# A change to a kernel

A Trainium2 kernel in Tile for eight cores. Each change is traced through the code before it is run; then its result is given, and at the end why.

## The inputs

From the reference program:

~~~python
kernel_name = 'mk_cond_seq_d2_seqx_r2_1871d7'
~~~

The reference program's inputs, by name, type and shape, before any split over the cores:

~~~text
x: bfloat16 [8, 512, 576]
cond_1152: bfloat16 [8, 576]
L0_cond_W_qkv: bfloat16 [576, 1728]
L0_cond_b_qkv: bfloat16 [1728]
L0_cond_W_proj: bfloat16 [576, 576]
L0_cond_b_proj: bfloat16 [576]
L0_cond_W_fc1: bfloat16 [576, 2304]
L0_cond_b_fc1: bfloat16 [2304]
L0_cond_W_fc2: bfloat16 [2304, 576]
L0_cond_b_fc2: bfloat16 [576]
L0_cond_W_ada: bfloat16 [576, 3456]
L0_cond_b_ada: bfloat16 [3456]
L1_cond_P: bfloat16 [576, 64]
L1_cond_W: bfloat16 [2016, 576]
L1_cond_b: bfloat16 [2016]
~~~

## The kernel

This version passes the check below. Parts that the changes do not touch are left out, as marked.

~~~python
import numpy as np
import concourse.bass as bass
from concourse import mybir
from concourse.libnrt import (
    PhysicalAddress,
    get_dma_mask_from_physical,
    logical_to_physical_core_id,
)
BF = mybir.dt.bfloat16
F32 = mybir.dt.float32
U32 = mybir.dt.uint32
ALU = mybir.AluOpType
ACT = mybir.ActivationFunctionType
L, C, H, D, FF, R = 512, 576, 16, 36, 2304, 64
NV = 2016
EPS = 1e-6
def input_shard_spec():
    return {
        "x": (("core_a", "core_b", "hbm"), None, None),
        "L1_cond_W": (("core_a", "core_b", "hbm"), None),
        "L1_cond_b": (("core_a", "core_b", "hbm"),),
    }
def _kw(j):
    return 128 if j < 4 else 64
def _kb(j):
    return 128 if j < 4 else 65
def kernel(tc, ins, outs):
    nc = tc.nc
    V, S, G, T = nc.vector, nc.scalar, nc.gpsimd, nc.tensor
    x, c = ins["x"], ins["cond_1152"]
    out = outs[0]
    eye = np.eye(128, dtype=np.float32)
    iu = np.triu(np.ones((64, 64), np.float32), 1)
    consts = np.zeros((128, 256), np.float32)
    consts[:, :128] = eye
    consts[:64, 128:192] = iu
    consts[:64, 192:256] = iu + 0.5 * np.eye(64)
    consts_d = nc.inline_tensor(consts.astype(mybir.dt.np(BF)), "consts_f")
    offs = np.array([[64 + b * NV + i * 63 - i * (i - 1) // 2 - i - 1 for b in range(8)] for i in range(64)], np.uint32)
    offs_d = nc.inline_tensor(offs, "offs_c")
    TAGS = {"hT": "a", "x3T": "a", "Wqkv": "h", "W2": "h", "W1": "i", "gath2": "i", "qkd": "j", "gath0": "j",
            "WadaA": "k", "gath1": "k", "xh": "l", "xh2": "l", "WLT": "lt", "mrow": "lt", "x3": "b", "oT": "b", "ob": "o2", "va": "o2"}
    ET = mybir.EngineType
    with (
        tc.sbuf_pool(name="w", bufs=1) as wp,
        tc.sbuf_pool(name="s2", bufs=2) as s2,
        tc.sbuf_pool(name="qr", bufs=2) as qp,
        tc.psum_pool(name="pa", bufs=2) as pa,
        tc.psum_pool(name="pb", bufs=1) as pb,
        tc.psum_pool(name="pm", bufs=3) as pmm,
        tc.tile_pool(name="dr", bufs=1, space=bass.MemoryType.DRAM) as dp,
    ):
        def wt(shape, dt, name):
            return wp.tile(shape, dt, name=name, tag=TAGS.get(name, name))
        def halves(ap):
            return ap.rearrange("p (n c) -> p n c", n=2)
        region = tc.manual_schedule(engines={ET.PE, ET.Activation, ET.DVE, ET.Pool})
        region.__enter__()
        region_sp = tc.manual_schedule(engines={ET.SP})
        region_sp.__enter__()
        xt = wt([128, 4, C], BF, "xt")
        call = wt([8, C], BF, "call")
        conb = wt([128, 256], BF, "conb")
        con = wt([128, 256], F32, "con")
        off_a = wt([64, 8], U32, "off_a")
        off_s = wt([64, 1], U32, "off_s")
        WadaA = wt([128, 5, 2 * C], BF, "WadaA")
        WadaS = wt([128, 5, 288], BF, "WadaS")
        Wqkv = wt([128, 5, 3 * C], BF, "Wqkv")
        Wpr = wt([128, 5, C], BF, "Wpr")
        b2b = wt([128, C], BF, "b2b")
        P = wt([128, 5, R], BF, "P")
        WL = wt([126, 2, C], BF, "WL")
        WLT = wt([128, 5, 252], BF, "WLT")
        def load_w(t, w, b, c0, c1, o, eng):
            n = c1 - c0
            eng.dma_start(out=t[:, 0:4, o:o + n], in_=w[0:512, c0:c1].rearrange("(k p) c -> p k c", p=128))
            eng.dma_start(out=t[0:64, 4, o:o + n], in_=w[512:576, c0:c1])
            eng.dma_start(out=t[64:65, 4, o:o + n], in_=b[c0:c1].rearrange("(o c) -> o c", o=1))
        wada, bada = ins["L0_cond_W_ada"], ins["L0_cond_b_ada"]
        wqkv, bqkv = ins["L0_cond_W_qkv"], ins["L0_cond_b_qkv"]
        Pd = ins["L1_cond_P"]
        nc.sync.dma_start(out=conb[:], in_=consts_d[:, :])
        for t0, t1 in ((0, 1), (1, 2), (2, 4)):
            nc.sync.dma_start(out=xt[:, t0:t1, :], in_=x[0, 128 * t0:128 * t1, :].rearrange("(t p) c -> p t c", p=128))
            if t0 == 0:
                nc.sync.dma_start(out=call[:], in_=c[:, :])
        for k in range(0, 4, 2):
            nc.sync.dma_start(out=WadaA[:, k:k + 2, :], in_=wada[k * 128:(k + 2) * 128, 0:2 * C].rearrange("(k p) c -> p k c", p=128))
        nc.sync.dma_start(out=WadaA[0:64, 4, :], in_=wada[512:576, 0:2 * C])
        nc.sync.dma_start(out=WadaA[64:65, 4, :], in_=bada[0:2 * C].rearrange("(o c) -> o c", o=1))
        load_w(Wqkv, wqkv, bqkv, 0, C, 0, nc.sync)
        load_w(Wqkv, wqkv, bqkv, C, 2 * C, C, nc.sync)
        pid_sp = nc.sync.partition_id()
        cs_ = bass.ds(pid_sp * 288 + 2 * C, 288)
        nc.sync.dma_start(out=WadaS[:, 0:4, :], in_=wada[0:512, cs_].rearrange("(k p) c -> p k c", p=128))
        nc.sync.dma_start(out=WadaS[0:64, 4, :], in_=wada[512:576, cs_])
        nc.sync.dma_start(out=WadaS[64:65, 4, :], in_=bada.rearrange("(o c) -> o c", o=1)[:, cs_])
        nc.sync.dma_start(out=WL[:], in_=ins["L1_cond_W"].rearrange("(t p) c -> p t c", p=126))
        nc.sync.dma_start(out=WLT[64:65, 4, :], in_=ins["L1_cond_b"].rearrange("(o c) -> o c", o=1))
        load_w(Wqkv, wqkv, bqkv, 2 * C, 3 * C, 2 * C, nc.sync)
        nc.sync.dma_start(out=off_a[:], in_=offs_d[:, :])
        ones_b = wt([128, 128], BF, "ones_b")
        G.memset(ones_b[:], 1.0)
# ... lines 105 to 112 left out
        def pad(name, n=1, bufs=2, dt=F32):
            if name not in pads:
                pads[name] = [0, []]
                for b in range(bufs):
                    t = wp.tile([128, n, 128], dt, name="%s_%d" % (name, b))
                    G.memset(t[:], 0.0)
                    pads[name][1].append(t)
            e = pads[name]
            e[0] += 1
            return e[1][e[0] % len(e[1])]
        for nm, n, bufs, dt in (("Gram", 1, 1, F32), ("Gramh", 1, 1, BF), ("Wh", 2, 2, BF), ("t1h", 1, 1, BF), ("cth", 1, 1, BF)):
            pad(nm, n, bufs, dt)
        PT = wt([128, 640], F32, "PT")
# ... lines 126 to 130 left out
        pcol = pb.tile([128, 5, 8], F32, name="pcol", tag="qr")
        V.memset(pcol[:, 4, :], 0.0)
        def dummy(n):
            for _ in range(n):
                wrm = pmm.tile([128, 512], F32, name="wrm", tag="mm")
                T.matmul(wrm[:, 0:256], lhsT=ones_b[:], rhs=ones_b[:, None, :].broadcast_to([128, 2, 128]), start=True, stop=True)
        CP = 640
        st = wt([128, 8, 2, 6], F32, "st")
        mv = wt([128, 8, 2], F32, "mv")
        rs = wt([128, 8], F32, "rs")
        def ln_stats(src, t0, nt, sl):
            for t in range(t0, t0 + nt):
                for g in range(2):
                    V.bn_stats(st[:, sl + t, g, :], src[:, t, g * 288:(g + 1) * 288])
                V.bn_aggr(mv[:, sl + t, :], st[:, sl + t, :, :])
                V.tensor_scalar(rs[:, sl + t:sl + t + 1], mv[:, sl + t, 1:2], EPS, None, ALU.add)
        def ln_rs(t0, nt, sl):
            a, b = sl + t0, sl + t0 + nt
            G.tensor_tensor(rs[:, a:b], rs[:, a:b], mhalf[:, 0:nt], ALU.pow)
        sm = wt([128, 8, 3], F32, "sm")
        def ln_stats_act(src, t, nt, sl):
            jka = s2.tile([128, C], BF, name="jka", bufs=1)
            i = sl + t
            S.activation(jka[:], src[:, t, :], ACT.Copy, accum_out=sm[:, i, 0:1])
            S.activation(sm[:, i, 1:2], sm[:, i, 0:1], ACT.Copy, scale=-1.0 / C)
            S.activation(jka[:], src[:, t, :], ACT.Square, bias=sm[:, i, 1:2], accum_out=sm[:, i, 2:3])
            S.activation(rs[:, i:i + 1], sm[:, i, 2:3], ACT.Copy, scale=1.0 / C, bias=EPS)
            S.activation(mv[:, i, 0:1], sm[:, i, 0:1], ACT.Copy, scale=1.0 / C)
        def ln_norm(dst, src, t0, nt, sl):
            for t in range(t0, t0 + nt):
                V.tensor_scalar(dst[:, t, :], src[:, t, :], mv[:, sl + t, 0:1], rs[:, sl + t:sl + t + 1], ALU.subtract, ALU.mult)
        ada = wt([128, 6, 5], F32, "ada")
        def mod_T(dst, src, t0, nt, s_sc, s_sh, j):
            w = _kw(j)
            pt = pmm.tile([128, L], BF, name="ptr", tag="mm")
            for t in range(nt):
                T.transpose(pt[0:w, t * 128:(t + 1) * 128], src[:, t0 + t, j * 128:j * 128 + w], idb)
            d_ = dst[0:w, j, t0 * 128:(t0 + nt) * 128]
            def evac(on_act):
                if on_act:
                    S.activation(d_, pt[0:w, 0:nt * 128], ACT.Identity, scale=ada[0:w, s_sc, j:j + 1], bias=ada[0:w, s_sh, j:j + 1])
                else:
                    V.tensor_scalar(d_, pt[0:w, 0:nt * 128], ada[0:w, s_sc, j:j + 1], ada[0:w, s_sh, j:j + 1], ALU.mult, ALU.add)
            return evac
        idb = conb[:, 0:128]
        idf = con[:, 0:128]
        id64 = con[0:64, 0:64]
        mSU = con[0:64, 128:192]
        mN = con[0:64, 192:256]
        xh = wt([128, 4, C], BF, "xh")
        def q(t, i=0):
            return t[0:64, i, 0:64]
        def mmq(out, lt, li, rt, ri):
            T.matmul(out, lhsT=lt[:, li, :], rhs=rt[:, ri, 0:64], start=True, stop=True)
        def psq(name, n=1):
            return pb.tile([128, n, 64], F32, name=name, tag="qr")
        U = wt([128, 5, 128], BF, "U")
        UT = wt([64, C], BF, "UT")
        UTs = wt([128, C], BF, "UTs")
        Gf = wt([128, C], BF, "Gf")
        Ar = wt([64, 64], F32, "Ar")
        jk = wt([64, 64], F32, "jk")
        gok = wt([128, 2], F32, "gok")
        G.memset(gok[:], 0.0)
        def qr_steps(NH=3, NF=2, NSW=9, NSH=5, LS=4):
# ... lines 196 to 206 left out
            pt = pb.tile([64, 640], BF, name="ppt", tag="qr")
# ... lines 208 to 247 left out
            put = pb.tile([128, 640], BF, name="put", tag="qr")
# ... lines 249 to 251 left out
            VV = Q1
# ... lines 253 to 255 left out
            for it in range(NSW + 1):
                sg = qp.tile([64, 1], F32, name="sg")
# ... lines 258 to 264 left out
                u = qp.tile([64, 1], F32, name="u")
# ... lines 266 to 276 left out
                d = qp.tile([64, 1], F32, name="d")
                V.tensor_tensor_reduce(out=jk[:], in0=pv2[0:64, 0], in1=id64, scale=-1.0, scalar=d0[:], op0=ALU.mult, op1=ALU.add, accum_out=d[:])
                VV = qp.tile([64, 2, 64], F32, name="VV")
# ... lines 280 to 283 left out
            EF = pad("Wb")
            N2 = pad("Us")
            SC = 2.0 ** -LS
            V.scalar_tensor_tensor(q(Au), Ar[:], SC, mSU, ALU.mult, ALU.mult)
            yield 1.2
            pAT = pb.tile([128, 128], F32, name="pAT", tag="qr")
# ... lines 290 to 324 left out
            for it in range(LS):
# ... lines 326 to 330 left out
                EF = E2
# ... lines 332 to 334 left out
            for n in range(2):
                cs = slice(n * 288, (n + 1) * 288)
                pg = pb.tile([128, 512], F32, name="pg", tag="qr")
# ... lines 338 to 342 left out
        def qr(n=1):
            for _ in range(n):
                due[:] = [0.0, next(qr_it, None) or 0.7]
        def tick(us):
            due[0] += us
            if due[0] >= due[1]:
                qr()
# ... lines 350 to 378 left out
        ptrs = [pa.tile([128, 4, 512], BF, name="ptr4", tag="ss"), pa.tile([128, 4, 512], BF, name="ptr4", tag="ss")]
        def x_tr(t):
            for j in range(5):
                w = _kw(j)
                T.transpose(ptrs[j % 2][0:w, j // 2, t * 128:(t + 1) * 128], xh[:, t, j * 128:j * 128 + w], idb)
        pda = pmm.tile([128, 2, 5], F32, name="pada", tag="mm")
        def pada(k):
            for s_ in range(2):
                for j in range(5):
                    w = _kw(j)
                    T.matmul(pda[0:w, s_, j:j + 1], lhsT=WadaA[0:_kb(k), k, s_ * C + j * 128:s_ * C + j * 128 + w],
                             rhs=scT[0:_kb(k), k:k + 1], start=False, stop=False)
        T.matmul(pda[:].rearrange("p s j -> p (s j)"), lhsT=ones_b[:], rhs=zb[:], start=True, stop=False)
        x_tr(0)
        x_tr(1)
# ... lines 394 to 400 left out
        pada(4)
        T.matmul(pda[:].rearrange("p s j -> p (s j)"), lhsT=ones_b[:], rhs=zb[:], start=False, stop=True)
        dummy(5)
        V.tensor_copy(ada[:, 0, :], pda[:, 0, :])
        V.tensor_scalar(ada[:, 1, :], pda[:, 1, :], 1.0, None, ALU.add)
        for j in range(5):
            w = _kw(j)
            if j % 2:
                S.activation(hT[0:w, j, :], ptrs[1][0:w, j // 2, :], ACT.Identity, scale=ada[0:w, 1, j:j + 1], bias=ada[0:w, 0, j:j + 1])
            else:
                V.tensor_scalar(hT[0:w, j, :], ptrs[0][0:w, j // 2, :], ada[0:w, 1, j:j + 1], ada[0:w, 0, j:j + 1], ALU.mult, ALU.add)
        for nm, n, bufs in (("Wb", 2, 2), ("t1", 1, 1), ("ct", 1, 1)):
            pad(nm, n, bufs)
# ... lines 414 to 416 left out
        def qk_chunk(m, on_act):
            pq = pmm.tile([128, L], F32, name="pq", tag="mm")
            for k in range(5):
                T.matmul(pq[:], lhsT=Wqkv[0:_kb(k), k, m * 128:(m + 1) * 128], rhs=hT[0:_kb(k), k, :], start=(k == 0), stop=(k == 4))
                tick(0.3)
            if on_act:
                S.activation(qkd[:, m, :], pq[:], ACT.Copy)
            else:
                V.tensor_copy(qkd[:, m, :], pq[:])
            for sec in range(2):
                for h in range(H):
                    r0 = sec * C + 36 * h
                    a, b = max(r0, m * 128), min(r0 + 36, (m + 1) * 128)
                    if a < b:
                        p = 64 * (h % 2) + a - r0
                        eng = nc.sync if nonlocal_nd[0] % 3 else nc.gpsimd
                        nonlocal_nd[0] += 1
                        eng.dma_start(out=qkp[sec][p:p + b - a, h // 2, :], in_=qkd[a - m * 128:b - m * 128, m, :])
        nonlocal_nd = [0]
        va = wt([128, 4, H, 37], BF, "va")
        o = wt([128, 4, CP], BF, "o")
        def v_tile(t, n):
            pv = pmm.tile([128, 512], F32, name="pv", tag="mm")
            for k in range(5):
                T.matmul(pv[:, 0:288], lhsT=hT[0:_kb(k), k, t * 128:(t + 1) * 128],
                         rhs=Wqkv[0:_kb(k), k, 2 * C + n * 288:2 * C + (n + 1) * 288], start=(k == 0), stop=(k == 4))
            tick(0.7)
            V.tensor_copy(va[:, t, 8 * n:8 * n + 8, 0:36], pv[:, 0:288].rearrange("p (h d) -> p h d", d=36))
        qT, kT = qkp
        HQ = 256
# ... lines 447 to 449 left out
        def scores(u):
            hf, hp = divmod(u, 8)
            q0 = hf * HQ
            pT = s2.tile([128, 2, 2, 2, HQ], BF, name="pT", bufs=5)
            pTs[u] = pT
            for kk in range(2):
                ps = pa.tile([128, 2, 2, HQ], F32, name="ps", tag="ss")
                for i in range(2):
                    kt = 2 * kk + i
                    for e in range(2):
                        T.matmul(ps[:, e, i, :], lhsT=kT[64 * e:64 * e + 36, hp, kt * 128:(kt + 1) * 128],
                                 rhs=qT[64 * e:64 * e + 36, hp, q0:q0 + HQ], start=True, stop=True)
                S.activation(pT[:, kk], ps[:], ACT.Exp, scale=1.0 / 6.0)
            tick(0.6)
        def values(u, tk=True):
            hf, hp = divmod(u, 8)
            pT = pTs.pop(u)
            po = pmm.tile([128, 2, 2, 37], F32, name="po", tag="mm")
            for qt in range(2):
                for e in range(2):
                    for kt in range(4):
                        T.matmul(po[:, qt, e, :], lhsT=pT[:, kt // 2, e, kt % 2, qt * 128:(qt + 1) * 128],
                                 rhs=va[:, kt, 2 * hp + e, :], start=(kt == 0), stop=(kt == 3))
            if tk:
                tick(0.4)
# ... lines 475 to 480 left out
        vd = dp.tile([64 + 8 * NV + 64, 1], F32, name="vd")
        ad = dp.tile([8, 8, 288], BF, name="ad")
# ... lines 483 to 487 left out
        def slice_w():
            for j0, j1 in ((0, 3), (3, 5)):
                pwl = pmm.tile([128, 3, 252], BF, name="pwl", tag="mm")
                for j in range(j0, j1):
                    for t in range(2):
                        T.transpose(pwl[0:_kw(j), j - j0, t * 126:(t + 1) * 126], WL[:, t, j * 128:j * 128 + _kw(j)], idb[0:126, 0:126])
                if j0 == 0:
                    V.tensor_copy(WLT[:, 0:3, :], pwl[:])
                else:
                    V.tensor_copy(WLT[:, 3, :], pwl[:, 0, :])
                    V.tensor_copy(WLT[0:64, 4, :], pwl[0:64, 1, :])
        def slice_a():
            pas = pmm.tile([8, 288], F32, name="pas", tag="mm")
            for k in range(5):
                T.matmul(pas[:], lhsT=scP[0:_kb(k), k, 0, :], rhs=WadaS[0:_kb(k), k, :], start=(k == 0), stop=(k == 4))
            V.tensor_copy(amy[:], pas[:])
        def slice_v():
            pvl = pmm.tile([128, 2, 16], F32, name="pvl", tag="mm")
            for t in range(2):
                for k in range(5):
                    T.matmul(pvl[0:126, t, :], lhsT=WLT[0:_kb(k), k, t * 126:(t + 1) * 126], rhs=scP[0:_kb(k), k, :, :], start=(k == 0), stop=(k == 4))
            vlo = wt([126, 2, 8], F32, "vlo")
            V.tensor_copy(vlo[:], pvl[0:126, :, 8:16])
            vsum = wt([126, 2, 8], F32, "vsum")
            V.tensor_tensor(vsum[:], pvl[0:126, :, 0:8], vlo[:], ALU.add)
            return vsum
        def slice_v2(vsum):
            pvt = pmm.tile([8, 256], F32, name="pvt", tag="mm")
            for t in range(2):
                T.transpose(pvt[:, t * 128:t * 128 + 126], vsum[:, t, :], idf[0:126, 0:126])
            V.tensor_copy(vmy[:].rearrange("p (t f) -> p t f", t=2), pvt[:].rearrange("p (t f) -> p t f", t=2)[:, :, 0:126])
            G.memset(zz[:], 0.0)
            nc.sync.dma_start(out=vd[0:64, :].rearrange("n o -> o n"), in_=zz[:])
            nc.sync.dma_start(out=vd[64 + 8 * NV:, :].rearrange("n o -> o n"), in_=zz[:])
            S.activation(off_s[:], off_a[:, bass.ds(pid, 1)], ACT.Copy)
            cvc = tc.collective(replica_groups=[list(range(8))], shared_outs=[vbody, ad[:]], sems=2)
            cv = cvc.__enter__()
            na = cv.remote_dma_broadcast_einops(ad[:], amy[:], remote_sem=cv.sems[1], repeat="R p f -> S p R f")
            nv = cv.remote_dma_broadcast_einops(vbody, vmy[:], remote_sem=cv.sems[0], repeat="R p f -> S p R f")
            def done():
                cv.wait_inc(cv.sems[1], na, acquire=[ad[:]])
                cv.wait_inc(cv.sems[0], nv, acquire=[vbody])
                cvc.__exit__(None, None, None)
            cv_done.append(done)
        cv_done = []
        def rows_in():
            cv_done[0]()
            mrow = wt([1, 2 * C], BF, "mrow")
            mrow_.append(mrow)
            adr = ad[bass.ds(pid_sp, 1), :, :].rearrange("b r f -> b (r f)")
            nc.sync.dma_start(out=mrow[:], in_=adr[:, C:3 * C])
            nc.sync.dma_start(out=ga[:], in_=adr[:, 0:C].broadcast_to([128, C]))
            nc.sync.dma_start(out=gm[:], in_=adr[:, 3 * C:4 * C].broadcast_to([128, C]))
            nc.sync.dma_start(out=b2b[:], in_=ins["L0_cond_b_fc2"].rearrange("(o c) -> o c", o=1).broadcast_to([128, C]))
            G.indirect_dma_start(out=Ar[:], out_offset=None, in_=vd[:, :],
                                 in_offset=bass.IndirectOffsetOnAxis(ap=off_s[:, 0:1], axis=0))
        def scale_wpr(k):
            G.tensor_tensor(Wpr[0:_kb(k), k, :], Wpr[0:_kb(k), k, :], ga[0:_kb(k), :], ALU.mult)
        def mlp_cols():
            mrow = mrow_[0]
            pmc = pmm.tile([128, 2, 5], F32, name="pmc", tag="mm")
            for s_ in range(2):
                for j in range(5):
                    T.matmul(pmc[0:_kw(j), s_, j:j + 1], lhsT=mrow[0:1, s_ * C + j * 128:s_ * C + j * 128 + _kw(j)], rhs=ones_b[0:1, 0:1],
                             start=True, stop=True)
            for w, a, b in ((128, 0, 4), (64, 4, 5)):
                V.tensor_copy(ada[0:w, 3, a:b], pmc[0:w, 0, a:b])
                V.tensor_scalar(ada[0:w, 4, a:b], pmc[0:w, 1, a:b], 1.0, None, ALU.add)
        qk_chunk(0, True)
        G.memset(U[:], 0.0)
        for nm, dt in (("Ush", BF), ("LTh", BF), ("Us", F32), ("LT", F32)):
            pad(nm, 1, 2, dt)
        qk_chunk(4, False)
        qk_chunk(5, True)
        slice_a()
        qk_chunk(1, False)
        slice_w()
        qk_chunk(6, True)
        scores(0)
        vsum = slice_v()
        v_tile(0, 0)
        scores(8)
        slice_v2(vsum)
        qk_chunk(2, False)
        scores(1)
        G.memset(va[:, :, :, 36:37], 1.0)
        v_tile(1, 0)
        v_tile(2, 0)
        scores(9)
        v_tile(3, 0)
        qk_chunk(7, False)
        scores(2)
        values(0)
        values(8)
        scores(10)
        qk_chunk(3, False)
        G.memset(UTs[64:128, :], 0.0)
        G.memset(Gf[64:128, :], 0.0)
        values(1)
        scores(3)
        qk_chunk(8, False)
        load_w(Wpr, ins["L0_cond_W_proj"], ins["L0_cond_b_proj"], 0, C, 0, nc.sync)
        rows_in()
        W1 = wt([128, 5, FF], BF, "W1")
        load_w(W1, ins["L0_cond_W_fc1"], ins["L0_cond_b_fc1"], 0, FF, 0, nc.sync)
        values(9)
        scores(11)
        values(2)
# ... lines 596 to 606 left out
        scale_wpr(1)
        W2 = wt([128, 18, C], BF, "W2")
        nc.sync.dma_start(out=W2[:], in_=ins["L0_cond_W_fc2"].rearrange("(k p) c -> p k c", p=128))
        scores(7)
        G.memset(o[:, :, C:CP], 1.0)
# ... lines 612 to 621 left out
        G.tensor_tensor(b2b[:], b2b[:], gm[:], ALU.mult)
        oT = wt([128, 4, 5, 128], BF, "oT")
        x2 = wt([128, 4, C], BF, "x2")
        x2p = wt([128, 4, C], BF, "x2p")
        xh2 = wt([128, 4, C], BF, "xh2")
        def o_tr(t, on_act):
            pt = pmm.tile([128, 5, 128], BF, name="pot", tag="mm")
            for j in range(5):
                T.transpose(pt[:, j, :], o[:, t, j * 128:(j + 1) * 128], idb)
            if on_act:
                S.activation(oT[:, t], pt[:], ACT.Copy)
            else:
                V.tensor_copy(oT[:, t], pt[:])
        def proj(t):
            for n in range(2):
                cs = slice(n * 288, (n + 1) * 288)
                pp = pmm.tile([128, 512], F32, name="pp", tag="mm")
                for k in range(5):
                    T.matmul(pp[:, 0:288], lhsT=oT[0:_kb(k), t, k, :], rhs=Wpr[0:_kb(k), k, cs],
                             start=(k == 0), stop=(k == 4))
                V.tensor_tensor(x2[:, t, cs], pp[:, 0:288], xt[:, t, cs], ALU.add)
        def x2b(t0, t1):
            for t in range(t0, t1):
                G.tensor_tensor(x2p[:, t, :], x2[:, t, :], b2b[:], ALU.add)
        scores(13)
        values(7)
        o_tr(0, False)
        o_tr(1, False)
        scores(14)
        values(12)
# ... lines 652 to 654 left out
        ln_stats_act(x2, 0, 1, 4)
        values(13, False)
        values(14, False)
        values(15, False)
        proj(1)
        ln_stats(x2, 1, 1, 4)
        ln_rs(0, 2, 4)
        ln_norm(xh2, x2, 0, 2, 4)
        o_tr(2, True)
        o_tr(3, True)
        proj(2)
        proj(3)
        for j in range(5):
            mod_T(h2T, xh2, 0, 2, 4, 3, j)(j % 2 == 0)
        ln_stats(x2, 2, 2, 4)
        ln_rs(2, 2, 4)
        x2b(0, 4)
        gT = wt([128, 18, L], BF, "gT")
        def fc1(hf, m):
            a, b = hf * HQ, (hf + 1) * HQ
            p1 = pmm.tile([128, 2, HQ], F32, name="pf1", tag="mm")
            for i in range(2):
                for k in range(5):
                    T.matmul(p1[:, i, :], lhsT=W1[0:_kb(k), k, (m + i) * 128:(m + i + 1) * 128], rhs=h2T[0:_kb(k), k, a:b],
                             start=(k == 0), stop=(k == 4))
            tick(1.3)
            S.activation(gT[:, m:m + 2, a:b], p1[:], ACT.Gelu_apprx_tanh)
        def modt_b(j0, j1):
            for j in range(j0, j1):
                mod_T(h2T, xh2, 2, 2, 4, 3, j)(False)
        after = {2: lambda: ln_norm(xh2, x2, 2, 2, 4), 8: lambda: modt_b(0, 1), 10: lambda: modt_b(1, 2), 12: lambda: modt_b(2, 3), 14: lambda: modt_b(3, 5)}
        for m in range(0, 18, 2):
            fc1(0, m)
# ... lines 688 to 690 left out
        def guard_a():
            G.tensor_scalar(rok[:, 0], rflat, 1e-15, None, ALU.is_ge)
            G.tensor_scalar(rok[:, 1], rflat, 1e15, None, ALU.is_le)
        def guard_b():
            V.tensor_tensor_reduce(out=rok[:, 0], in0=rok[:, 0], in1=rok[:, 1], scale=1.0, scalar=0.0, op0=ALU.mult, op1=ALU.add, accum_out=gok[:, 0:1])
            pfl = pb.tile([1, 2], F32, name="pfl", tag="qr")
            T.matmul(pfl[:], lhsT=ones_f[:], rhs=gok[:], start=True, stop=True)
            fl = wt([1, 2], F32, "fl")
            V.tensor_copy(fl[:], pfl[:])
            V.tensor_tensor(fl[:, 0:1], fl[:, 0:1], fl[:, 1:2], ALU.add)
            V.tensor_scalar(flag[:], fl[:, 0:1], 128 * 64 + 63.5, None, ALU.is_lt)
# ... lines 702 to 713 left out
        def careful_qr():
# ... lines 715 to 725 left out
            with tc.For_i(0, 40):
# ... lines 727 to 735 left out
                pwt = pb.tile([128, 128], F32, name="pwt", tag="qr")
# ... lines 737 to 745 left out
            put = pb.tile([128, 640], BF, name="put", tag="qr")
# ... lines 747 to 751 left out
            VV = qp.tile([64, 2, 64], F32, name="VV")
# ... lines 753 to 768 left out
            V.tensor_scalar(sg[:, 0:1], sg[:, 0:1], -1.0, None, ALU.add)
            V.tensor_scalar(UTs[0:64, :], UT[:], sg[:, 0:1], None, ALU.mult)
            EF = Wb
            V.scalar_tensor_tensor(q(t1), Ar[:], 2.0 ** -10, mSU, ALU.mult, ALU.mult)
            pAT = pb.tile([128, 128], F32, name="pAT", tag="qr")
            T.transpose(pAT[:], t1[:, 0, :], idf)
            B, N = Gm, ct
# ... lines 776 to 789 left out
            V.tensor_tensor(q(EF, 1), ev[:], pod[0:64, 0], ALU.add)
            with tc.For_i(0, 10):
                pe = psq("pe", 2)
                mmq(pe[:, 0], EF, 1, EF, 0)
# ... lines 794 to 797 left out
            for n in range(2):
                cs = slice(n * 288, (n + 1) * 288)
                pg = pb.tile([128, 512], F32, name="pg", tag="qr")
                T.matmul(pg[:, 0:288], lhsT=Fs[:, 0, :], rhs=UTs[:, cs], start=True, stop=True)
                V.tensor_scalar(Gf[0:64, cs], pg[0:64, 0:288], sg[:, 0:1], None, ALU.mult)
        def flat(ap):
            return ap.rearrange("p o c -> p (o c)")
        def attention_max():
            with tc.For_i(0, 8) as hp:
                with tc.For_i(0, 4) as t:
                    kq = s2.tile([128, 4, 512], BF, name="pT", bufs=5)
                    for e in range(2):
                        pr = slice(64 * e, 64 * e + 36)
                        V.tensor_copy(kq[pr, 0, :], flat(kT[pr, bass.ds(hp, 1), :]))
                        V.tensor_copy(kq[pr, 1, 0:128], flat(qT[pr, bass.ds(hp, 1), bass.ds(t * 128, 128)]))
                    for e in range(2):
                        pr = slice(64 * e, 64 * e + 36)
                        ps = pmm.tile([128, L], F32, name="psm", tag="mm")
                        T.matmul(ps[:], lhsT=kq[pr, 1, 0:128], rhs=kq[pr, 0, :], start=True, stop=True)
                        mx = s2.tile([128, 2], F32, name="mx")
                        V.tensor_reduce(out=mx[:, 0:1], in_=ps[:], axis=mybir.AxisListType.X, op=ALU.max)
                        V.tensor_scalar(mx[:, 1:2], mx[:, 0:1], -1.0 / 6.0, None, ALU.mult)
                        px_ = s2.tile([128, 4, 512], BF, name="pT", bufs=5)
                        S.activation(px_[:, 0, :], ps[:], ACT.Exp, scale=1.0 / 6.0, bias=mx[:, 1:2])
                        pt = pmm.tile([128, 4, 128], BF, name="ptm", tag="mm")
                        for k in range(4):
                            T.transpose(pt[:, k, :], px_[:, 0, k * 128:(k + 1) * 128], idb)
                        V.tensor_copy(px_[:, 1, :], pt[:].rearrange("p k q -> p (k q)"))
                        po = pmm.tile([128, 37], F32, name="pom", tag="mm")
                        for k in range(4):
                            T.matmul(po[:], lhsT=px_[:, 1, k * 128:(k + 1) * 128], rhs=flat(va[:, k, bass.ds(hp * 2 + e, 1), :]), start=(k == 0), stop=(k == 3))
                        V.reciprocal(mx[:, 0:1], po[:, 36:37])
                        V.tensor_scalar(flat(o[:, bass.ds(t, 1), bass.ds(hp * 72 + e * 36, 36)]), po[:, 0:36], mx[:, 0:1], None, ALU.mult)
        def careful_mlp():
            with tc.For_i(0, 4) as t:
                pt = pmm.tile([128, 5, 128], BF, name="pot", tag="mm")
                for j in range(5):
                    T.transpose(pt[:, j, :], flat(o[:, bass.ds(t, 1), j * 128:(j + 1) * 128]), idb)
                V.tensor_copy(oT[:, 0], pt[:])
                for n in range(2):
                    cs = slice(n * 288, (n + 1) * 288)
                    pp = pmm.tile([128, 512], F32, name="pp", tag="mm")
                    for k in range(5):
                        T.matmul(pp[:, 0:288], lhsT=oT[0:_kb(k), 0, k, :], rhs=Wpr[0:_kb(k), k, cs], start=(k == 0), stop=(k == 4))
                    V.tensor_tensor(flat(x2[:, bass.ds(t, 1), cs]), pp[:, 0:288], flat(xt[:, bass.ds(t, 1), cs]), ALU.add)
            for t in range(4):
                G.tensor_tensor(x2p[:, t, :], x2[:, t, :], b2b[:], ALU.add)
            ln_stats(x2, 0, 4, 4)
            ln_rs(0, 4, 4)
            ln_norm(xh2, x2, 0, 4, 4)
            with tc.For_i(0, 4) as t:
                pt = pmm.tile([128, 5, 128], BF, name="pot", tag="mm")
                for j in range(5):
                    w = _kw(j)
                    T.transpose(pt[0:w, j, :], flat(xh2[:, bass.ds(t, 1), j * 128:j * 128 + w]), idb)
                for j in range(5):
                    w = _kw(j)
                    V.tensor_scalar(h2T[0:w, j, bass.ds(t * 128, 128)], pt[0:w, j, :], ada[0:w, 4, j:j + 1], ada[0:w, 3, j:j + 1], ALU.mult, ALU.add)
            with tc.For_i(0, 18) as m:
                p1 = pmm.tile([128, L], F32, name="pf1", tag="mm")
                for k in range(5):
                    T.matmul(p1[:], lhsT=W1[0:_kb(k), k, bass.ds(m * 128, 128)], rhs=h2T[0:_kb(k), k, :], start=(k == 0), stop=(k == 4))
                S.activation(flat(gT[:, bass.ds(m, 1), :]), p1[:], ACT.Gelu_apprx_tanh)
        pfs = {}
        def fc2_mm(t, n, mid=None):
            if (t, n) not in pfs:
                pfs[t, n] = pa.tile([128, 512], F32, name="pf2", tag="ss")
            for k in range(18):
                T.matmul(pfs[t, n][:, 0:288], lhsT=gT[:, k, t * 128:(t + 1) * 128], rhs=W2[:, k, n * 288:(n + 1) * 288], start=(k == 0), stop=(k == 17))
                if mid and k in mid:
                    mid[k]()
        fc2_mm(0, 0)
        with tc.If(fv > 0):
            careful_qr()
            attention_max()
            careful_mlp()
            fc2_mm(0, 0)
        x3 = wt([128, 4, CP], BF, "x3")
        G.memset(x3[:, :, C:CP], 0.0)
        ob = wt([128, 4, C], BF, "ob")
        x3T = wt([128, 4, 5, 128], BF, "x3T")
        zT = wt([128, 4, 128], BF, "zT")
        def fc2(t, n, mid=None):
            fc2_mm(t, n, mid)
            fc2_ev(t, n)
        def fc2_ev(t, n):
            cs = slice(n * 288, (n + 1) * 288)
            V.tensor_tensor(x3[:, t, cs], pfs[t, n][:, 0:288], gm[:, cs], ALU.mult)
            V.tensor_tensor(x3[:, t, cs], x3[:, t, cs], x2p[:, t, cs], ALU.add)
        def rot_a1(t):
            pt = pmm.tile([128, 2, 128], BF, name="px", tag="mm")
            for j in range(2):
                T.transpose(pt[:, j, :], x3[:, t, j * 128:(j + 1) * 128], idb)
            S.activation(x3T[:, t, 0:2], pt[:], ACT.Copy)
        def rot_a2(t):
            pt = pmm.tile([128, 3, 128], BF, name="px", tag="mm")
            for j in range(2, 5):
                T.transpose(pt[:, j - 2, :], x3[:, t, j * 128:(j + 1) * 128], idb)
            S.activation(x3T[:, t, 2:5], pt[:], ACT.Copy)
        def rot_a(t):
            pt = pmm.tile([128, 5, 128], BF, name="px", tag="mm")
            for j in range(5):
                T.transpose(pt[:, j, :], x3[:, t, j * 128:(j + 1) * 128], idb)
            S.activation(x3T[:, t], pt[:], ACT.Copy)
        def rot_b(t):
            pz = pmm.tile([128, 128], F32, name="pz", tag="mm")
            for j in range(5):
                T.matmul(pz[:], lhsT=U[:, j, :], rhs=x3T[:, t, j, :], start=(j == 0), stop=(j == 4))
            V.tensor_copy(zT[:, t, :], pz[:])
        def rot_c(t):
            for n in range(2):
                cs = slice(n * 288, (n + 1) * 288)
                pr = pmm.tile([128, 512], F32, name="pr", tag="mm")
                T.matmul(pr[:, 0:288], lhsT=zT[:, t, :], rhs=Gf[:, cs], start=True, stop=True)
                V.tensor_tensor(ob[:, t, cs], pr[:, 0:288], x3[:, t, cs], ALU.add)
        gath0 = wt([128, 7, C], BF, "gath0")
        gath1 = wt([128, 7, C], BF, "gath1")
        gath2 = wt([128, 2, 7, C], BF, "gath2")
        gath = [gath0[:], gath1[:], gath2[:, 0], gath2[:, 1]]
        region_sp.__exit__(None, None, None)
        def send(cc, t):
            for arm in tc.SwitchCoreId([ET.Pool, ET.SP]):
                rank = arm.logical % 8
                root = logical_to_physical_core_id(arm.logical - rank, arm.node_id_4, trn_type="TRN2")
                if rank == 0:
                    if t == 0:
                        cc.wait_entry_barrier(synchronizes=[gath0[:], gath1[:], gath2[:]])
                    total = 0
                    for r in range(1, 8):
                        src = logical_to_physical_core_id(arm.logical + r, arm.node_id_4, trn_type="TRN2")
                        total += bin(get_dma_mask_from_physical(src, root)).count("1")
                    nc.sync.dma_start(out=out[0, t * 128:(t + 1) * 128, :], in_=ob[:, t, :])
                    cc.wait_inc(cc.sems[t], total, acquire=[gath[t]])
                    nc.sync.dma_start(out=out[1:8, t * 128:(t + 1) * 128, :].rearrange("b p c -> p b c"), in_=gath[t])
                else:
                    pa_ = PhysicalAddress.from_phys(root, node_id=arm.node_id_4)
                    cc.remote_dma(gath[t][:, rank - 1, :], ob[:, t, :], remote_sem=cc.sems[t],
                                  pid=pa_.pnc, routing_id=pa_.rid, dma_engine_mask=get_dma_mask_from_physical(arm.pa.phys, root))
        with tc.collective(replica_groups=[list(range(8))], shared_outs=[gath0[:], gath1[:], gath2[:]], sems=4) as cc:
            for t in range(4):
                mid0 = {8: lambda: rot_a(t - 1), 14: lambda: rot_b(t - 1)} if t else None
                if t:
                    fc2(t, 0, mid0)
                else:
                    fc2_ev(0, 0)
                if t:
                    mid1 = {2: lambda: rot_c(t - 1)}
                    if t == 3:
                        mid1[10] = lambda: rot_a1(3)
                    fc2(t, 1, mid1)
                    send(cc, t - 1)
                else:
                    fc2(t, 1)
            rot_a2(3)
            rot_b(3)
            rot_c(3)
            send(cc, 3)
        region.__exit__(None, None, None)
~~~

## The check

Each version is built for the chip and then run in the instruction-level simulator with its race detector on. The run must end, and the outputs must be finite and agree with the reference within bounds. A version can fail by a data race, a semaphore race, a deadlock, NaN or inf, wrong values, a read of memory that it has not written, or a refusal by the build. The simulator fills memory that was never written with NaN and refuses most reads of bytes that still belong to an earlier tile. Tile gives a tile its slot at its first write; tiles of one tag take their slots in the order in which the code first writes them, while other ready work may be reordered; a deadlock over slots is found when the kernel is built.

## Change 1, to the kernel above

~~~diff
--- before.py
+++ after.py
@@ -39,7 +39,7 @@
     offs = np.array([[64 + b * NV + i * 63 - i * (i - 1) // 2 - i - 1 for b in range(8)] for i in range(64)], np.uint32)
     offs_d = nc.inline_tensor(offs, "offs_c")
     TAGS = {"hT": "a", "x3T": "a", "Wqkv": "h", "W2": "h", "W1": "i", "gath2": "i", "qkd": "j", "gath0": "j",
-            "WadaA": "k", "gath1": "k", "xh": "l", "xh2": "l", "WLT": "lt", "mrow": "lt", "x3": "b", "oT": "b", "ob": "o2", "va": "o2"}
+            "WadaA": "k", "gath1": "k", "xh": "l", "xh2": "l", "x2pT": "l", "WLT": "lt", "mrow": "lt", "x3": "b", "oT": "b", "ob": "o2", "va": "o2"}
     ET = mybir.EngineType
     with (
         tc.sbuf_pool(name="w", bufs=1) as wp,
@@ -532,10 +532,10 @@
         cv_done = []
         def rows_in():
             cv_done[0]()
-            mrow = wt([1, 2 * C], BF, "mrow")
+            mrow = wt([1, 3 * C], BF, "mrow")
             mrow_.append(mrow)
             adr = ad[bass.ds(pid_sp, 1), :, :].rearrange("b r f -> b (r f)")
-            nc.sync.dma_start(out=mrow[:], in_=adr[:, C:3 * C])
+            nc.sync.dma_start(out=mrow[:], in_=adr[:, C:4 * C])
             nc.sync.dma_start(out=ga[:], in_=adr[:, 0:C].broadcast_to([128, C]))
             nc.sync.dma_start(out=gm[:], in_=adr[:, 3 * C:4 * C].broadcast_to([128, C]))
             nc.sync.dma_start(out=b2b[:], in_=ins["L0_cond_b_fc2"].rearrange("(o c) -> o c", o=1).broadcast_to([128, C]))
@@ -545,14 +545,15 @@
             G.tensor_tensor(Wpr[0:_kb(k), k, :], Wpr[0:_kb(k), k, :], ga[0:_kb(k), :], ALU.mult)
         def mlp_cols():
             mrow = mrow_[0]
-            pmc = pmm.tile([128, 2, 5], F32, name="pmc", tag="mm")
-            for s_ in range(2):
+            pmc = pmm.tile([128, 3, 5], F32, name="pmc", tag="mm")
+            for s_ in range(3):
                 for j in range(5):
                     T.matmul(pmc[0:_kw(j), s_, j:j + 1], lhsT=mrow[0:1, s_ * C + j * 128:s_ * C + j * 128 + _kw(j)], rhs=ones_b[0:1, 0:1],
                              start=True, stop=True)
             for w, a, b in ((128, 0, 4), (64, 4, 5)):
                 V.tensor_copy(ada[0:w, 3, a:b], pmc[0:w, 0, a:b])
                 V.tensor_scalar(ada[0:w, 4, a:b], pmc[0:w, 1, a:b], 1.0, None, ALU.add)
+                V.tensor_copy(ada[0:w, 5, a:b], pmc[0:w, 2, a:b])
         qk_chunk(0, True)
         G.memset(U[:], 0.0)
         for nm, dt in (("Ush", BF), ("LTh", BF), ("Us", F32), ("LT", F32)):
@@ -910,12 +911,62 @@
                 pr = pmm.tile([128, 512], F32, name="pr", tag="mm")
                 T.matmul(pr[:, 0:288], lhsT=zT[:, t, :], rhs=Gf[:, cs], start=True, stop=True)
                 V.tensor_tensor(ob[:, t, cs], pr[:, 0:288], x3[:, t, cs], ALU.add)
+        x2pT = wt([128, 2, 5, 128], BF, "x2pT")
+        obp = wt([64, 2, C], BF, "obp")
+        G.memset(x3T[64:128, 2:4, 4, :], 0.0)
+        def x2p_T(t):
+            pt = pmm.tile([128, 5, 128], BF, name="px", tag="mm")
+            for j in range(5):
+                T.transpose(pt[0:_kw(j), j, :], x2p[:, t, j * 128:j * 128 + _kw(j)], idb)
+            S.activation(x2pT[:, t - 2, 0:4], pt[:, 0:4], ACT.Copy)
+            S.activation(x2pT[0:64, t - 2, 4], pt[0:64, 4], ACT.Copy)
+        def fc2_T(t, a, n, mid):
+            pf = pa.tile([128, 2, 4, 128], F32, name="pft", tag="ss")
+            ts_ = slice(t * 128 + a, t * 128 + a + n)
+            i = 0
+            for j in range(5):
+                w = _kw(j)
+                d_ = pf[0:w, j % 2, j // 2, 0:n]
+                for k in range(18):
+                    T.matmul(d_, lhsT=W2[:, k, j * 128:j * 128 + w], rhs=gT[:, k, ts_], start=(k == 0), stop=(k == 17))
+                    if i in mid:
+                        mid[i]()
+                    i += 1
+                V.scalar_tensor_tensor(x3T[0:w, t, j, a:a + n], d_, ada[0:w, 5, j:j + 1], x2pT[0:w, t - 2, j, a:a + n], ALU.mult, ALU.add)
+        def rot_T(t, a, n, dst):
+            sl = slice(a, a + n)
+            parts = ((0, 256, 0, 2), (256, 320, 2, 5))
+            prs = []
+            def ident(p, j):
+                c0 = j * 128 - parts[p][0]
+                T.matmul(prs[p][0:n, c0:c0 + _kw(j)], lhsT=x3T[0:_kw(j), t, j, sl], rhs=idb[0:_kw(j), 0:_kw(j)], start=False, stop=False)
+            def first():
+                for p, (c0, w, j0, j1) in enumerate(parts):
+                    prs.append(pmm.tile([128, 512], F32, name="pr", tag="mm"))
+                    T.matmul(prs[p][0:n, 0:w], lhsT=UTs[64:128, 0:n], rhs=Gf[64:128, c0:c0 + w], start=True, stop=False)
+                    for j in range(j0, min(j1, 4)):
+                        ident(p, j)
+                pz = pmm.tile([128, 128], F32, name="pz", tag="mm")
+                for j in range(5):
+                    T.matmul(pz[:, 0:n], lhsT=U[:, j, :], rhs=x3T[:, t, j, sl], start=(j == 0), stop=(j == 4))
+                V.tensor_copy(zT[:, t, sl], pz[:, 0:n])
+                ident(1, 4)
+            def second():
+                for p, (c0, w, j0, j1) in enumerate(parts):
+                    T.matmul(prs[p][0:n, 0:w], lhsT=zT[:, t, sl], rhs=Gf[:, c0:c0 + w], start=False, stop=True)
+                    if p == 0:
+                        S.activation(dst[:, c0:c0 + w], prs[p][0:n, 0:w], ACT.Copy)
+                    else:
+                        V.tensor_copy(dst[:, c0:c0 + w], prs[p][0:n, 0:w])
+            return first, second
         gath0 = wt([128, 7, C], BF, "gath0")
         gath1 = wt([128, 7, C], BF, "gath1")
         gath2 = wt([128, 2, 7, C], BF, "gath2")
-        gath = [gath0[:], gath1[:], gath2[:, 0], gath2[:, 1]]
+        pieces = [(0, 128, ob[:, 0, :], gath0[:]), (128, 128, ob[:, 1, :], gath1[:]), (256, 128, ob[:, 2, :], gath2[:, 0]),
+                  (384, 64, obp[:, 0, :], gath2[0:64, 1]), (448, 64, obp[:, 1, :], gath2[64:128, 1])]
         region_sp.__exit__(None, None, None)
         def send(cc, t):
+            k0, nk, src_, gt = pieces[t]
             for arm in tc.SwitchCoreId([ET.Pool, ET.SP]):
                 rank = arm.logical % 8
                 root = logical_to_physical_core_id(arm.logical - rank, arm.node_id_4, trn_type="TRN2")
@@ -926,30 +977,29 @@
                     for r in range(1, 8):
                         src = logical_to_physical_core_id(arm.logical + r, arm.node_id_4, trn_type="TRN2")
                         total += bin(get_dma_mask_from_physical(src, root)).count("1")
-                    nc.sync.dma_start(out=out[0, t * 128:(t + 1) * 128, :], in_=ob[:, t, :])
-                    cc.wait_inc(cc.sems[t], total, acquire=[gath[t]])
-                    nc.sync.dma_start(out=out[1:8, t * 128:(t + 1) * 128, :].rearrange("b p c -> p b c"), in_=gath[t])
+                    nc.sync.dma_start(out=out[0, k0:k0 + nk, :], in_=src_)
+                    cc.wait_inc(cc.sems[t], total, acquire=[gt])
+                    nc.sync.dma_start(out=out[1:8, k0:k0 + nk, :].rearrange("b p c -> p b c"), in_=gt)
                 else:
                     pa_ = PhysicalAddress.from_phys(root, node_id=arm.node_id_4)
-                    cc.remote_dma(gath[t][:, rank - 1, :], ob[:, t, :], remote_sem=cc.sems[t],
+                    cc.remote_dma(gt[:, rank - 1, :], src_, remote_sem=cc.sems[t],
                                   pid=pa_.pnc, routing_id=pa_.rid, dma_engine_mask=get_dma_mask_from_physical(arm.pa.phys, root))
-        with tc.collective(replica_groups=[list(range(8))], shared_outs=[gath0[:], gath1[:], gath2[:]], sems=4) as cc:
-            for t in range(4):
-                mid0 = {8: lambda: rot_a(t - 1), 14: lambda: rot_b(t - 1)} if t else None
-                if t:
-                    fc2(t, 0, mid0)
-                else:
-                    fc2_ev(0, 0)
-                if t:
-                    mid1 = {2: lambda: rot_c(t - 1)}
-                    if t == 3:
-                        mid1[10] = lambda: rot_a1(3)
-                    fc2(t, 1, mid1)
-                    send(cc, t - 1)
-                else:
-                    fc2(t, 1)
-            rot_a2(3)
-            rot_b(3)
-            rot_c(3)
+        with tc.collective(replica_groups=[list(range(8))], shared_outs=[gath0[:], gath1[:], gath2[:]], sems=5) as cc:
+            fc2_ev(0, 0)
+            fc2(0, 1, {6: lambda: x2p_T(2)})
+            fc2(1, 0, {8: lambda: rot_a(0), 14: lambda: rot_b(0)})
+            fc2(1, 1, {2: lambda: rot_c(0), 12: lambda: x2p_T(3)})
+            send(cc, 0)
+            fc2_T(2, 0, 128, {20: lambda: rot_a(1), 31: lambda: rot_b(1), 40: lambda: rot_c(1)})
+            send(cc, 1)
+            r1, r2 = rot_T(2, 0, 128, ob[:, 2, :])
+            fc2_T(3, 0, 64, {10: r1, 26: r2})
+            send(cc, 2)
+            r3, r4 = rot_T(3, 0, 64, obp[:, 0, :])
+            fc2_T(3, 64, 64, {10: r3, 26: r4})
             send(cc, 3)
+            r5, r6 = rot_T(3, 64, 64, obp[:, 1, :])
+            r5()
+            r6()
+            send(cc, 4)
         region.__exit__(None, None, None)
~~~

### Trace

1. The hunks in order.
   - `TAGS`: adds `x2pT` to tag "l", beside `xh` and `xh2`.
   - `rows_in`: `mrow` grows to [1, 1728] and its load reads `adr[:, C:4 * C]`. Tag "lt" is shared with `WLT`.
   - `mlp_cols`: `pmc` grows to [128,3,5], and `ada[:, 5, :]` is written.
   - New tiles and code: `x2pT`, `obp`, a Pool memset of part of `x3T`, `x2p_T`, `fc2_T` (tag "ss"), `rot_T` (tag "mm").
   - `pieces` replaces `gath`. There are five sends, and the last two have 64 rows.
   - `send` takes its rows, source and destination from `pieces`. The collective gets `sems=5`, and the final schedule is rewritten.

2. Does the wider `mrow` stay in range? `ad` is [8,8,288], so one row of `adr` holds 2304 = 4C elements, and `C:4C` is 1728 of them. `mrow[0:1, 2*C + j*128 ...]` ends at 1152+512+64 = 1728. That third section is the same `3C:4C` that is broadcast into `gm`. `ada` is [128,6,5], so slot 5 exists. The copies read `pmc[0:128, 2, 0:4]` and `pmc[0:64, 2, 4:5]`, exactly what the matmuls wrote. Each column is its own one-shot group, so a later `start=True` clears bits but not data.

3. Space. `mrow` needs 3456 bytes against 2520 for `WLT` (a slot of 2528, padded to 32), so "lt" grows by 928 bytes. `x2pT` needs 2*5*128*2 = 2560 and fits in the 4608 of "l". `obp` adds 2*576*2 = 2304. Growth is about 3.2 KiB. Several tiles (in lines 105 to 112, 126 to 130 and later) are not printed, so the total cannot be formed. The printed ones already take most of the partition, so a residual doubt stays.

4. Slot order for `x2pT` and `x3T`. `xh2` is last touched in `modt_b` or in `careful_mlp`, both ahead of `x2p_T(2)` in the code. `x3T` takes tag "a" after `hT`; its first write is now the Pool memset, placed after the `If`, where no printed line reads `hT` any more. Neither release waits on something later in the code.

5. `x2p_T(t)`: each transpose gives `pt[0:w, j, :]` from `x2p[:, t, ...]`, and w is 64 at j=4. ACT reads `pt[:, 0:4]` and `pt[0:64, 4]`, both written. `x2p` itself comes from `x2b(0, 4)`, or again from `careful_mlp`, earlier.

6. `fc2_T(2, 0, 128, ...)`. `pf` is 2*4*128*4 = 4096 bytes, two banks, as `ps` already uses under "ss". Bank is j%2, column block is j//2:
   - j=0: bank 0, block 0, i=0..17.
   - j=1: bank 1, block 0, i=18..35.
   - j=2: bank 0, block 1, i=36..53.
   - j=4: bank 0, block 2, w=64, i=72..89.

   Could j=2's `start=True` ruin j=0? The Trainium skill's PSUM page says the flag clears bits over the bank and leaves data. The j=0 group has closed by then, so its values survive. PE writing bank 0 while DVE reads j=0 from it would collide, but both accesses are to one tile and Tile orders same-bank accesses of two engines.

7. Operands and arithmetic of that step. `lhsT=W2[:, k, j*128:+w]` and `rhs=gT[:, k, ts_]` give [w, n], channels by tokens. `scalar_tensor_tensor(out, in0, scalar, in1, op0, op1)` follows the order used for `q(Au)`. It computes pf*gm + x2p, the formula of `fc2_ev`. One tensor is in PSUM, the other in SBUF, and the scalar is [w,1] F32. The SBUF inputs start at partition 0. So it is legal, and it rounds less than before.

8. Is all of `x3T[:, t, 4, :]` defined for t=2,3? STT writes rows 0:64, and `G.memset(x3T[64:128, 2:4, 4, :], 0.0)` writes the rest, before the K=128 matmul with `U`. For t=0,1 `rot_a` writes all 128 rows from `x3`, whose padding is memset.

9. `rot_T` groups. Part 0 covers columns 0:256 with j=0,1; part 1 covers 256:576 with j=2,3,4 at offsets 0, 128, 256 (to 320). The opening matmul multiplies `UTs[64:128, 0:n]` by `Gf[64:128, ...]`. The printed memsets zero both, and printed later writes touch rows 0:64; some `qr_steps` writes are left out. It supplies zeros with `start=True` over every column, so the later `start=False` writes add. `ident` gives x3 back as [n, w], and the last matmul adds zT times `Gf`. The sum equals pr + x3 of the old `rot_c`.

10. Do row tiles clash in one bank? The opening matmul sits on rows 64..127 (K=64) and `ident(1, 4)` on rows 0..63, both into `prs[1]`. The PSUM page warns about different row tiles writing one bank together. Between them come `ident(1,2)` and `ident(1,3)`, with K=128 over the whole array, and five `pz` matmuls. The TensorE page states that matmuls start and complete in program order, and full-array matmuls share rows with either tile, so the two narrow ones cannot overlap.

11. Slots of "mm" (3 buffers). r1 runs at i=10 of `fc2_T(3,0,64)` and takes `prs[0]`, `prs[1]`, `pz`: three. Until r2 at i=26 no other "mm" tile is opened; `pf` lives in "ss". r2 frees the two `prs`, and the `zT` copy freed `pz`. r3/r4 and r5/r6 repeat this. DVE order is the `zT` copy, then STT j=0 (after i=17), then the r2 copy; each waits on PE work already issued earlier. No cycle forms. In `fc2_T(2)`, `rot_a(1)`, `rot_b(1)`, `rot_c(1)` at 20, 31, 40 use at most two "mm" tiles each and free them.

12. "ss" has two slots: pf2(0,0), pf2(0,1), pf2(1,0), pf2(1,1), then three `pft`. Each is evacuated by DVE before the tile two places later needs its slot.

13. Sends. Rows 0, 128, 256, 384, 448 with lengths 128,128,128,64,64 sum to 512. `gath2[0:64, 1]` and `gath2[64:128, 1]` are disjoint, each with its own semaphore index 3 and 4, within `sems=5`. The source `obp[:, 1, :]` has 64 partitions and so does its destination. `total` counts engine bits of the mask as before, per semaphore. Could 64 rows raise fewer increments? The DMA page's rule for k allows 16 for 64 rows; how the masked remote call counts is not stated. The entry barrier remains under `t == 0`, the first send.

14. Both halves of each `dst` are written (ACT 0:256, DVE 256:576) before the send that follows `second`. `send(cc, 2)` follows r2 and `send(cc, 4)` follows r6. The leftover `rot_a1` and `rot_a2` are never called.

15. Weighing. The riskiest new access is the open accumulation in `prs` across r1 and r2; it is closed by the zero matmul with `start=True` over all columns and by three "mm" slots being enough. Remaining doubts are the untotalled SBUF space and the 64-row remote sends. The forecast is a pass.

Verdict before the run: it passes the check (chance of passing: 78 in 100).

### Result

The version failed with a data race.

~~~text
concourse.bass_interp.WorkerRaceCondition: Worker process crashed during simulation: 1 (exit code 1), 2 (exit code 1), 3 (exit code 1), 4 (exit code 1), 5 (exit code 1), 6 (exit code 1), 8 (exit code 1)
Worker 1 raised bass_rust.PsumBankConflict: PSUM bank conflict (core 0): PE WRITE(pr_3807) and the earlier PE WRITE(pr_3807) both use PSUM bank 7, partitions 0-31, and nothing orders them: the earlier instruction is PE instruction #2288 and engine PE is only synchronized with PE instructions through #2258. PSUM collision: two Tensor Engine matmuls from different row tiles (stationary operands at SBUF partitions 64 and 0, tiling mode 64x128) write the same PSUM bank quadrant (partitions 0-127 and 0-127) without ordering. The PE array runs different row tiles of one tiling mode concurrently; on  [cut]
Prior Instruction I-3808 :  PE Matmult out=[dt.float32@pr_3807_set:[[512, 128], [1, 320]]] in=[dt.bfloat16@Gf_197_set+37120:[[576, 64], [1, 320]], dt.bfloat16@UTs_196_set+36864:[[576, 64], [1, 128]]] start_tensor_calc=True stop_tensor_calc=False tile_size=(64, 128) tile_position=(64, 0) ldweights=False  layer=timed_kernel
Current Instruction I-3818 :  PE Matmult out=[dt.float32@pr_3807_set+256:[[512, 128], [1, 64]]] in=[dt.bfloat16@conb_120_set:[[256, 64], [1, 64]], dt.bfloat16@x3T_2217_set+1792:[[2560, 64], [1, 128]]] start_tensor_calc=False stop_tensor_calc=False tile_size=(64, 128) tile_position=(0, 0) ldweights=False  layer=timed_kernel
Prior Instruction Traceback:
File "kernel.py", line 996, in kernel
fc2_T(3, 0, 64, {10: r1, 26: r2})
File "kernel.py", line 933, in fc2_T
mid[i]()
File "kernel.py", line 946, in first
T.matmul(prs[p][0:n, 0:w], lhsT=UTs[64:128, 0:n], rhs=Gf[64:128, c0:c0 + w], start=True, stop=False)
Current Instruction Trace
~~~

## Trying a fix

The message names two PE writes to `pr_3807` in PSUM bank 7 with no order between them. The earlier, I-3808, is the opening matmul of `first`: `UTs[64:128, 0:n]` by `Gf[64:128, ...]`, 320 columns, tile_position (64, 0). The later, I-3818, is `ident(1, 4)`: `_kw(4)` is 64, so it uses rows 0:64 at position (0, 0). Its offset 256 and 64 columns lie inside those 320. Both lines come from the change. Step 10 relied on the intervening K=128 matmuls, but queue order does not order different row tiles of one mode. One repair is to keep these two from being different row tiles of one mode. Contracting `ident` over all 128 rows does so: the memset zeroes rows 64:128 of block 4, and `idb[64:128, 0:64]` is zero. Both later pieces share `ident`. The end of the collision text is cut.

~~~diff
--- before.py
+++ after.py
@@ -940,5 +940,5 @@
             def ident(p, j):
                 c0 = j * 128 - parts[p][0]
-                T.matmul(prs[p][0:n, c0:c0 + _kw(j)], lhsT=x3T[0:_kw(j), t, j, sl], rhs=idb[0:_kw(j), 0:_kw(j)], start=False, stop=False)
+                T.matmul(prs[p][0:n, c0:c0 + _kw(j)], lhsT=x3T[:, t, j, sl], rhs=idb[:, 0:_kw(j)], start=False, stop=False)
             def first():
                 for p, (c0, w, j0, j1) in enumerate(parts):
~~~

Every matmul after the opening one in either `prs` bank now has K=128, so no second narrow row tile meets the one at rows 64:128. The added rows contribute zero, and the `U` matmul already reads them. No space, slot or output column changes. The crash came before the rotations of the half-tile pieces and before the run ended, so the 64-row remote sends and their `total` counts remain untested and carry most of the remaining doubt. Chance of passing: 77 in 100.

The patched version passed the check.

The pass confirms that the pair was the fault, with its like in the two later pieces, and the check reported no other on the paths it ran: the half-tile pieces and the 64-row sends also came through. The patched version was not run on a chip. It cures the fault, since the opening matmul is now the only narrow row tile in either `prs` bank. It adds no wait and gives up no part of the change; the added rows only contribute zeros.

## Why change 1 failed

The deciding rule is in the Trainium skill's PSUM page: different row tiles may not access one bank at once, and software must synchronize them. Before the change, `rot_c` filled each `pr` with a single K=128 matmul and added `x3` on the Vector engine, so no such pair existed.

The skill measures such collisions, but two K=128 `ident` and five `pz` matmuls stand between this pair. Whether they keep it apart on a chip is unsettled.

The trace in hindsight. Step 10 found the exact pair and closed it wrongly: "full-array matmuls share rows with either tile, so the two narrow ones cannot overlap". It took the TensorE page's in-order start and completion as exclusion. That same page shows matmuls on different row tiles starting about 4 ns apart, so ordered ones can still overlap. The shielding by the full-array matmuls was inferred. Step 15 carried the error on: it called the accumulation in `prs` closed and left the row tiles out of its remaining doubts.

The printed lines add no wait that orders `ident(1, 4)` after the opening matmul. The operand slices `UTs[64:128, ...]` and `x3T[0:_kw(j), ...]` with `_kw(4)` = 64 showed this before the run.

The other counts hold on recount: 2560 and 2304 bytes, the trip numbers of `fc2_T`, three "mm" slots.

To carry over. When two matmuls of one tiling mode use different row tiles, such as K=64 operands that start at partitions 0 and 64, and write the same bank and quadrant, look for a wait that orders them, whether or not they belong to one accumulation group. Without one or an explicit drain, give each row tile its own bank or make the matmuls stop being different row tiles of one mode. PE program order, even with full-array matmuls between, does not satisfy the check.
